# A change to a kernel

A Trainium2 kernel in raw Bass. Each change is traced through the code before it is run; then its result is given, and at the end why.

## The inputs

From the reference program:

~~~python
kernel_name = 'mk_prb_d1_jaxref_r8_f8fe02'
_drawn_inputs = setup_inputs
def setup_inputs(seed: int=0):
    np.random.seed(seed)
    _w = jnp.asarray
    def _L0_attn_setup():
        import jax, jax.numpy as jnp
        import numpy as np
        B, N, D = (2, 1024, 128)
        H = 16
        HD = D // H
        EPS = 1e-06
        def _feature_map(a):
            return jax.nn.elu(a) + 1.0
        key = jax.random.key(seed)
        ks = jax.random.split(key, 5)
        scale = 1.0 / np.sqrt(D)
        return {'x': jax.random.normal(ks[0], (B, N, D), dtype=jnp.float32), 'Wq': jax.random.normal(ks[1], (D, D), dtype=jnp.float32) * scale, 'Wk': jax.random.normal(ks[2], (D, D), dtype=jnp.float32) * scale, 'Wv': jax.random.normal(ks[3], (D, D), dtype=jnp.float32) * scale, 'Wo': jax.random.normal(ks[4], (D, D), dtype=jnp.float32) * scale}
    _L0_attn_in = _L0_attn_setup()
    def _L0_ffn_setup():
        import jax, jax.numpy as jnp
        import numpy as np
        E, D, F = (8, 128, 512)
        B, S = (4, 256)
        def _layernorm(x, g, b, eps=1e-05):
            mu = jnp.mean(x, axis=-1, keepdims=True)
            var = jnp.var(x, axis=-1, keepdims=True)
            return (x - mu) * jax.lax.rsqrt(var + eps) * g + b
        key = jax.random.key(seed)
        ks = jax.random.split(key, 5)
        return {'input_features': jax.random.normal(ks[0], (B, S, D), jnp.float32), 'centroids': jax.random.normal(ks[1], (E, D), jnp.float32) * 0.1, 'ln_g': jnp.ones((E, D), jnp.float32), 'ln_b': jnp.zeros((E, D), jnp.float32), 'w1': jax.random.normal(ks[2], (E, F, D), jnp.float32) * (1.0 / np.sqrt(D).astype(np.float32)), 'b1': jnp.zeros((E, F), jnp.float32), 'w2': jax.random.normal(ks[3], (E, D, F), jnp.float32) * (1.0 / np.sqrt(F).astype(np.float32)), 'b2': jnp.zeros((E, D), jnp.float32)}
    _L0_ffn_in = _L0_ffn_setup()
    _d = {'L0_attn_x': _L0_attn_in['x'], 'L0_attn_Wq': _L0_attn_in['Wq'], 'L0_attn_Wk': _L0_attn_in['Wk'], 'L0_attn_Wv': _L0_attn_in['Wv'], 'L0_attn_Wo': _L0_attn_in['Wo'], 'L0_ffn_centroids': _L0_ffn_in['centroids'], 'L0_ffn_ln_g': _L0_ffn_in['ln_g'], 'L0_ffn_ln_b': _L0_ffn_in['ln_b'], 'L0_ffn_w1': _L0_ffn_in['w1'], 'L0_ffn_b1': _L0_ffn_in['b1'], 'L0_ffn_w2': _L0_ffn_in['w2'], 'L0_ffn_b2': _L0_ffn_in['b2']}
    _x0 = _d['L0_attn_x']
    _d['L0_attn_x'] = jax.random.normal(jax.random.fold_in(jax.random.key(seed), 1), (16, 256, 128), dtype=_x0.dtype)
    del _x0
    return _d
def setup_inputs(seed=0):
    import zlib
    import numpy as np
    out = dict(_drawn_inputs(seed))
    spreads = {'L0_ffn_ln_g': (1.0, 0.2),
     'L0_ffn_ln_b': (0.0, 0.276),
     'L0_ffn_b1': (0.0, 0.284),
     'L0_ffn_b2': (0.0, 0.1)}
    factors = {'L0_attn_Wq': 7.135, 'L0_attn_Wk': 3.773}
    for name, (base, spread) in spreads.items():
        noise = np.random.default_rng([zlib.crc32(name.encode()), seed]).standard_normal(out[name].shape)
        drawn = base * np.exp(spread * noise) if base else spread * noise
        out[name] = jnp.asarray(drawn.astype(out[name].dtype))
    for name, factor in factors.items():
        out[name] = (out[name] * factor).astype(out[name].dtype)
    return out
~~~

## The kernel

This version passes the check below. Parts that the changes do not touch are left out, as marked.

~~~python
import concourse.bass as bass
from concourse import mybir
from contextlib import ExitStack
def linear_attention_and_routed_experts(
    nc, x_dram, wq_dram, wk_dram, wv_dram, wo_dram, cent_dram, g_dram, b_dram, w1_dram, b1_dram, w2_dram, b2_dram, out_dram,
):
    f32, bf16, i32 = mybir.dt.float32, mybir.dt.bfloat16, mybir.dt.int32
    ALU = mybir.AluOpType
    ACT = mybir.ActivationFunctionType
    AX = mybir.AxisListType
    P = 128
    NB, NS, D = x_dram.shape
    NTOK = NB * NS
    NT = NTOK // P
    TB = NS // P
    _, FC, E = b1_dram.shape
    F = FC * P
    H = 16
    HD = D // H
# ... lines 20 to 26 stand in the diff
    X_FIRST = 4
    TG = 4
# ... lines 29 to 56 stand in the diff
            return ctx.enter_context(nc.sbuf_tensor(name, shape, dt))
# ... lines 58 to 67 stand in the diff
        b1 = sb("b1", [P, FC, E])
        b2 = sb("b2", [P, E * D])
        ident = sb("ident", [P, P])
        head_mask = sb("head_mask", [P, KVW])
# ... lines 72 to 84 stand in the diff
        z = sb("z", [P, NT, ZW])
        base = sb("base", [P, NT, D])
        xnT = sb("xnT", [P, NT * P])
        stats = sb("stats", [P, 2, TC, 6])
        ms_a, ms_b = sb("ms_a", [P, 3, TC]), sb("ms_b", [P, 2, TC])
        mean = sb("mean", [P, NT])
# ... lines 91 to 94 left out
        rstd = sb("rstd", [P, NCH, 2, TC])
# ... lines 96 to 101 left out
        first = sb("first", [P, NT])
        chosen = sb("chosen", [P, E, NT], bf16)
        upto = sb("upto", [P, E * NT + 1])
# ... lines 105 to 122 stand in the diff
        q_neg, q_exp = k_neg, k_exp
        feat_q = sb("feat_q", [P, 2, TB * P])
# ... lines 125 to 127 left out
        rows = z
# ... lines 129 to 132 left out
        weight = sb("weight", [P, 2, 1])
        y_own = sb("y_own", [P, 2, D])
# ... lines 135 to 141 stand in the diff
        y_in = [sem(f"y_in{c}") for c in range(PIECES)]
        summed = sem("summed")
# ... lines 144 to 160 stand in the diff
        ht_done, ht_copied, att_done, base_ready = (sem(n) for n in ("ht_done", "ht_copied", "att_done", "base_ready"))
        turn_done, rowsT_ready, zt_ready, h_done, h_ready, y_done, y_own_ready, weight_ready, y_ready = (
            sem(n) for n in ("turn_done", "rowsT_ready", "zt_ready", "h_done", "h_ready", "y_done", "y_own_ready", "weight_ready", "y_ready"))
        block = ctx.enter_context(nc.Block())
        def wait_for(eng, s, n):
# ... lines 166 to 175 stand in the diff
            def __init__(self, eng):
                self.eng, self.loaded = eng, {}
# ... lines 178 to 182 left out
            def expert(self, s):
                v, at = self.word(s)
                return (v >> at) & 7 if at else v & 7
            def tile(self, s):
                v, at = self.word(s)
# ... lines 188 to 200 stand in the diff
            sp.dma_start(b1[:, :, :], b1_dram).then_inc(bias_in, 16)
# ... lines 202 to 210 stand in the diff
                sp.dma_start(w1_now[:, s % W1_RING, :], w1_dram[:, bass.ds(e * F, F)]).then_inc(w1_in[s % W1_RING], 16)
            sp.wait_ge(expert_ready, 1)
# ... lines 213 to 215 left out
            sp.wait_ge(y_out, 16 * NT)
            for c in range(PIECES):
                part = slice(c * TP, (c + 1) * TP)
                sp.dma_start(y_back[:, part, 0:D], y_t[:, part, :]).then_inc(y_in[c], 16)
# ... lines 220 to 231 stand in the diff
            pool.wait_ge(const_step, 3)
            g.affine_select(out=ident[:, :], in_=ident[:, :], compare_op=ALU.not_equal, fill=1.0, base=0,
                            pattern=[[-1, P]], channel_multiplier=1).then_inc(ident_ready, 1)
# ... lines 235 to 240 left out
            for col, shape in ((head_mask[:, 0:D], [0, HD]), (head_mask[:, D:KVW], [0, 1])):
                v = col.rearrange("p (h j) -> p h j", h=H)
                g.affine_select(out=v, in_=v, compare_op=ALU.is_ge, fill=0.0, base=HD - 1,
                                pattern=[[HD, H], shape], channel_multiplier=-1).then_inc(const_ready, 1)
            g.affine_select(out=before[:, :], in_=before[:, :], compare_op=ALU.is_ge, fill=0.0, base=-1,
                            pattern=[[1, P]], channel_multiplier=-1).then_inc(const_ready, 1)
            g.iota(rank_e[:, :, :], pattern=[[-1, E], [0, NT]], base=E, channel_multiplier=0, **fine).then_inc(const_ready, 1)
# ... lines 248 to 264 stand in the diff
                    out=rows[:, t, :], out_offset=None, in_=z_dram,
                    in_offset=bass.IndirectOffsetOnAxis(ap=token_at[:, t:t + 1], axis=0),
                ).then_inc(gather_in[t % AHEAD], 16)
            def scatter(t):
                pool.wait_ge(y_ready, min(t + E, NSTEP))
                g.indirect_dma_start(
                    out=y_dram, out_offset=bass.IndirectOffsetOnAxis(ap=token_at[:, t:t + 1], axis=0),
                    in_=y_rows[:, t, :], in_offset=None,
# ... lines 273 to 283 stand in the diff
            a = nc.scalar
            def sqrt_of(c):
                act.wait_ge(var_ready, c + 1)
                a.activation(std[:, c, :, :], var_e[:, c, :, :], ACT.Sqrt).then_inc(std_ready, 1)
            def copy_xnT(gr):
                act.wait_ge(xt_done, gr + 1)
                a.activation(xnT[:, gr * TG * P:(gr + 1) * TG * P], bank[gr % 2][:, :], ACT.Copy).then_inc(xnT_ready, 1)
# ... lines 291 to 294 left out
            def normalise(gr):
                act.wait_ge(rstd_ready, gr * TG // TC + 1)
# ... lines 297 to 334 stand in the diff
                exp_of_k(b, b % 2)
            def exp_of_q(b, par):
                act.wait_ge(q_done, b + 1)
                wait_for(act, q_ready, b - 1)
                a.activation(q_neg[:, par, :], bank[Q][:, 0:TB * P], ACT.Relu, scale=-1.0).then_inc(q_neg_ready, 1)
                act.wait_ge(q_neg_ready, b + 1)
                a.activation(q_exp[:, par, :], q_neg[:, par, :], ACT.Exp, scale=-1.0).then_inc(q_exp_ready, 1)
            def copy_headsT(b, par):
                act.wait_ge(ht_done, b + 1)
                a.activation(headsT[:, par, :], bank[HT][:, 0:TB * P], ACT.Copy).then_inc(ht_copied, 1)
            def hidden(s, par, e):
                act.wait_ge(h_done, s + 1)
                for c in range(FC):
                    last = a.activation(hT[:, par, c * P:(c + 1) * P], bank[2 + par][:, c * P:(c + 1) * P], ACT.Relu,
                                        bias=b1[:, c, bass.ds(e, 1)])
                last.then_inc(h_ready, 1)
# ... lines 351 to 357 stand in the diff
            steps = Steps(act)
            copy_rowsT(0)
            copy_rowsT(1)
            for s in range(NSTEP):
                if (b := batch(s, 0)) is not None:
                    exp_of_q(b, b % 2)
                if s + 2 < NT:
                    copy_rowsT(s + 2)
# ... lines 366 to 371 stand in the diff
            pe.wait_ge(ident_ready, 1)
            def transpose_x(gr):
                pe.wait_ge(xn_by_dve, gr + 1)
                pe.wait_ge(xn_by_act, gr + 1)
                wait_for(pe, xnT_ready, gr - 1)
# ... lines 377 to 405 stand in the diff
                t_.matmul(bank[RANKS][:, E * NT:2 * E * NT], ones[:, :], hot, start=True, stop=True).then_inc(ranks_done, 1)
            def tokens():
                pe.wait_ge(tile_val_ready, 2)
                for t in range(NT):
                    if t % TH == 0:
                        pe.wait_ge(lane_ready, t // TH + 1)
                    last = t_.matmul(bank[TOKENS][:, 0:2 * NT], lane_hot[:, :, t], tile_val[:, :, :, t].rearrange("p a s -> p (a s)"),
# ... lines 413 to 445 stand in the diff
                t_.matmul(bank[Q][:, 0:TB * P], wq[:, :], xnT[:, b * (TB * P):(b + 1) * (TB * P)], start=True, stop=True)\
# ... lines 447 to 452 stand in the diff
                                   start=True, stop=True)
                mm.then_inc(num_done, 1)
            def turn_heads(b, par):
                pe.wait_ge(heads_ready, b + 1)
                wait_for(pe, ht_copied, b)
                for j in range(TB):
                    mm = t_.transpose(bank[HT][:, j * P:(j + 1) * P], heads[:, par, j, :], ident[:, :])
                mm.then_inc(ht_done, 1)
            def out_project(b, par):
                pe.wait_ge(ht_copied, b + 1)
                wait_for(pe, base_ready, b)
                for j in range(TB):
                    mm = t_.matmul(bank[OUT][:, j * D:(j + 1) * D], headsT[:, par, j * P:(j + 1) * P], wo[:, :],
                                   start=True, stop=True)
                mm.then_inc(att_done, 1)
# ... lines 468 to 471 left out
            def hidden(s, par):
                pe.wait_ge(zt_ready, s + 1)
                pe.wait_ge(w1_in[s % W1_RING], 16 * (s // W1_RING + 1))
                for c in range(FC):
                    last = t_.matmul(bank[2 + par][:, c * P:(c + 1) * P], w1_now[:, s % W1_RING, c * P:(c + 1) * P], zT[:, par, :],
                                     start=True, stop=True)
                last.then_inc(h_done, 1)
            def second(s, par, e):
                pe.wait_ge(h_ready, s + 1)
                wait_for(pe, y_own_ready, s if y_bank(s) == y_bank(s - 1) else s - 1)
                for c in range(FC):
# ... lines 483 to 489 stand in the diff
            steps = Steps(pe)
            turn_rows(0)
            turn_rows(1)
            for s in range(NSTEP + 1):
# ... lines 494 to 502 left out
                    second(s - 1, (s - 1) % 2, steps.expert(s - 1))
                if (b := batch(s, 2)) is not None:
# ... lines 505 to 510 stand in the diff
            def statistics(c):
                if c < NCH:
                    dve.wait_ge(x_in[c] if c else x_first_in, 16)
                    for j in range(TC):
                        if c == 0 and j == X_FIRST:
                            dve.wait_ge(x_in[c], 16)
# ... lines 517 to 557 left out
                        yield
# ... lines 559 to 564 stand in the diff
            for c in range(NCH):
# ... lines 566 to 572 left out
            def sum_rows(c):
                part = slice(c * TC, (c + 1) * TC)
                dve.wait_ge(xn_by_act, (c + 1) * TC // TG)
                dve.wait_ge(xn_by_dve, (c + 1) * TC // TG)
                v_.tensor_tensor(base[:, part, :], x[:, part, :], xn[:, part, :], ALU.add).then_inc(sum_ready, 1)
            steps_done = [0]
            def then(ins):
                steps_done[0] += 1
                ins.then_inc(route, 1)
                dve.wait_ge(route, steps_done[0])
            ahead = upto[:, 0:E * NT].rearrange("p (e t) -> p e t", e=E)
# ... lines 584 to 591 stand in the diff
                    dve.wait_ge(const_ready, 4)
                then(v_.tensor_tensor(rt_a[:, :, part], aff.rearrange("p t e -> p e t"),
                                      aff_max[:, part].unsqueeze(1).to_broadcast([P, E, TC]), ALU.is_equal))
                then(v_.tensor_tensor(rt_b[:, :, part], rt_a[:, :, part], rank_e[:, :, part], ALU.mult))
                then(v_.tensor_reduce(first[:, part], rt_b[:, :, part].rearrange("p e t -> p t e"), AX.X, ALU.max))
                last = v_.tensor_tensor(chosen[:, :, part], rank_e[:, :, part], first[:, part].unsqueeze(1).to_broadcast([P, E, TC]), ALU.is_equal)
# ... lines 598 to 607 stand in the diff
                then(v_.tensor_tensor_scan(upto[:, 1:], ones_f[:, :], total_p, 0.0, ALU.mult, ALU.add))
                then(v_.tensor_tensor(rt_b[:, :, :], ahead, rank_p, ALU.add))
                then(v_.tensor_tensor(rt_a[:, :, :], rt_b[:, :, :], chosen[:, :, :], ALU.mult))
                then(v_.tensor_reduce(pos[:, :], rt_a[:, :, :].rearrange("p e t -> p t e"), AX.X, ALU.add))
                then(v_.tensor_scalar(pos_up[:, :], pos[:, :], -(P - 1) / 2.0, TO_TILES, ALU.add, ALU.add))
# ... lines 613 to 653 stand in the diff
            sum_rows(3)
            def features_k(b):
                dve.wait_ge(sum_ready, b * TB // TC + 1)
# ... lines 657 to 671 stand in the diff
                v_.scalar_tensor_tensor(feat_q[:, par, :], bank[Q][:, 0:TB * P], 0.0, q_exp[:, par, :], ALU.max, ALU.add)\
                  .then_inc(q_ready, 1)
            def divide(b, par, between):
                dve.wait_ge(num_done, b + 1)
                nd = bank[NUM][:, 0:TB * KVW].rearrange("p (j c) -> p j c", j=TB)
                v_.tensor_scalar(den[:, :, :], nd[:, :, D:KVW], EPS_ATT, None, ALU.add).then_inc(den_ready, 1)
# ... lines 678 to 685 left out
            def add_attention(b):
                dve.wait_ge(att_done, b + 1)
                dve.wait_ge(sum_ready, NCH)
                two = base[:, b * TB:(b + 1) * TB, :]
                v_.tensor_tensor(two, bank[OUT][:, 0:TB * D].rearrange("p (j d) -> p j d", j=TB), two, ALU.add).then_inc(base_ready, 1)
            def turned(s, par, e, tile):
                dve.wait_ge(rowsT_ready, min(s + 1, NT))
                wait_for(dve, h_done, s - 1)
                v_.tensor_scalar(zT[:, par, :], one(rowsT, tile), ln_g[:, bass.ds(e, 1)], ln_b[:, bass.ds(e, 1)],
# ... lines 695 to 703 stand in the diff
                dve.wait_ge(y_own_ready, s + 1)
                wait_for(dve, y_ready, s)
                v_.scalar_tensor_tensor(one(y_rows, tile), y_own[:, par, :], weight[:, par, :], one(y_rows, tile), ALU.mult, ALU.add)\
                  .then_inc(y_ready, 1)
# ... lines 708 to 713 stand in the diff
                if s >= 2:
# ... lines 715 to 722 left out
                add = (lambda: add_attention(done)) if done is not None else (lambda: None)
                if b is not None:
# ... lines 725 to 730 stand in the diff
                dve.wait_ge(base_ready, NB)
                v_.tensor_tensor(base[:, part, :], base[:, part, :], y_back[:, part, 0:D], ALU.add).then_inc(summed, 1)
def kernel(L0_attn_x, L0_attn_Wq, L0_attn_Wk, L0_attn_Wv, L0_attn_Wo, L0_ffn_centroids, L0_ffn_ln_g, L0_ffn_ln_b,
# ... lines 734 to 737 left out
    P = 128
    x = np.ascontiguousarray(L0_attn_x)
    w1, b1, w2 = (np.asarray(v) for v in (L0_ffn_w1, L0_ffn_b1, L0_ffn_w2))
    E, F, D = w1.shape
# ... lines 742 to 762 left out
~~~

## The check

Each version is built for the chip and then run in the instruction-level simulator with its race detector on. The run must end, and the outputs must be finite and agree with the reference within bounds. A version can fail by a data race, a semaphore race, a deadlock, NaN or inf, wrong values, a read of memory that it has not written, or a refusal by the build. The simulator fills memory that was never written with NaN and refuses most reads of bytes that still belong to an earlier tile. The race detector takes semaphore waits and drains, with what follows from them, as order. Queue order serves between TensorE's matmuls and transposes, except in the row-tile case below; on another engine it does not order a compute instruction's write after an earlier compute instruction's read, whatever the distance. It also counts as data races, when nothing orders them, two engines on one PSUM bank and 32-partition quadrant, reads included; two matmuls from different row tiles of one tiling mode into one bank and quadrant; and two Pool instructions in which different Q7 cores both read or both write the same 16 partitions, the cores being counted from each operand's start partition. A wait on an engine's compute instruction covers its earlier compute instructions. Most reads of SBUF or PSUM bytes last written under another tensor's name are refused, padding included.

## Change 1, to the kernel above

~~~diff
--- before.py
+++ after.py
@@ -20,7 +20,7 @@
     KVW = D + H
     NSTEP = NT + E - 1
     ZW = D + 4
-    Z_ALPHA, Z_RANK = D, D + 1
+    Z_ALPHA = D
     EPS_LN, EPS_ATT = 1e-5, 1e-6
     NCH = 4
     TC = NT // NCH
@@ -29,28 +29,31 @@
     XN_ACT = 1
     NG = NT // TG
     LAG = 1
-    V_BANKS = 2
-    V_EARLY, V_MID = 2, 12
+    V_BANKS = 3
+    Z_DVE = 2
+    Z_LATE = 1
+    K_EARLY = 6
+    KV_PER_BANK = 3
     KV_BANKS = 2
     KV_LAG = 3
     AHEAD = 4
     W1_RING = 4
-    HALVES = 2
-    TH = NT // HALVES
+    PARTS = 4
+    TH = NT // PARTS
     PER_WORD = 3
-    SPAN = 2
-    BEHIND = 14
+    IN_STEPS = 14
+    Q_AHEAD = 7
     PIECES = 8
     TP = NT // PIECES
     TO_TILES = 1.5 * P * 2.0 ** 23
     WORDS = NSTEP // PER_WORD
     assert D == P and TB == 2 and NSTEP == WORDS * PER_WORD and 8 * NT <= 256 and E == 8
-    x_t = x_dram.rearrange("b (j p) d -> p (b j) d", p=P)
-    out_t = out_dram.rearrange("b (j p) d -> p (b j) d", p=P)
+    x_t = x_dram.rearrange("b (p j) d -> p b j d", p=P)
+    out_t = out_dram.rearrange("b (p j) d -> p b j d", p=P)
     z_dram = nc.dram_tensor("z_rows", (NTOK, ZW), f32, kind="Internal").ap()
     y_dram = nc.dram_tensor("y_rows_out", (NTOK, D), f32, kind="Internal").ap()
-    y_t = y_dram.rearrange("(t p) d -> p t d", p=P)
-    z_t = z_dram.rearrange("(t p) d -> p t d", p=P)
+    y_t = y_dram.rearrange("(p t) d -> p t d", p=P)
+    z_t = z_dram.rearrange("(p t) d -> p t d", p=P)
     ctx = ExitStack()
     with ctx:
         def sb(name, shape, dt=f32):
@@ -58,10 +61,10 @@
         def sem(name):
             return ctx.enter_context(nc.semaphore(name))
         bank = [ctx.enter_context(nc.psum_tensor(f"bank{i}", [P, 512], f32)) for i in range(8)]
-        AFF, RANKS, TOKENS = (4, 5, 6, 7), 4, 5
+        RANKS, TOKENS, KV_EARLY, KV_LATE = 7, 4, 5, 2
         ZT, Q, NUM, HT, OUT = 0, 1, 4, 5, 7
-        wq, wk, wv, wo = (sb(n, [P, D]) for n in ("wq", "wk", "wv", "wo"))
-        cent = sb("cent", [P, E])
+        wq, wk, wo = (sb(n, [P, D]) for n in ("wq", "wk", "wo"))
+        cent_wv = sb("cent_wv", [P, E + D])
         ln_g, ln_b = sb("ln_g", [P, E]), sb("ln_b", [P, E])
         w1_now = sb("w1_now", [P, W1_RING, F])
         w2 = sb("w2", [P, E * FC * D])
@@ -72,13 +75,16 @@
         before = sb("before", [P, P], bf16)
         ones = sb("ones", [P, P], bf16)
         lane_neg = sb("lane_neg", [P, P, NT], bf16)
+        lane_row = sb("lane_row", [P, P], bf16)
         tile_start = sb("tile_start", [P, NT, NT], bf16)
+        start_row = sb("start_row", [P, NT], bf16)
         tile_no = sb("tile_no", [P, NT], bf16)
         part_no = sb("part_no", [P, 1])
         rank_e = sb("rank_e", [P, E, NT])
         ones_f = sb("ones_f", [P, E * NT])
         reach = sb("reach", [P, NSTEP, E - 1])
         step_8 = sb("step_8", [1, NSTEP])
+        step_pos = sb("step_pos", [P, NSTEP])
         place_in_word = sb("place_in_word", [1, PER_WORD])
         x = sb("x", [P, NT, D])
         xn = sb("xn", [P, NT, D])
@@ -105,18 +111,18 @@
         pos = sb("pos", [P, NT])
         pos_up = sb("pos_up", [P, NT])
         lo_neg, hi = sb("lo_neg", [P, NT], bf16), sb("hi", [P, NT], bf16)
-        lane_hot = sb("lane_hot", [P, P, NT], bf16)
+        lane_hot = lane_neg
         tile_hot = sb("tile_hot", [P, NT, NT], bf16)
         tile_val = sb("tile_val", [P, 2, NT, NT], bf16)
         tok_c = sb("tok_c", [P, 2, NT])
         token_at = sb("token_at", [P, NT], i32)
         starts = sb("starts", [P, E - 1])
         past = sb("past", [P, NSTEP, E - 1])
-        ex_f, ex_rank = sb("ex_f", [P, NSTEP]), sb("ex_rank", [P, NSTEP])
+        ex_f, row_pos, row_ex, own = (sb(n, [P, NSTEP]) for n in ("ex_f", "row_pos", "row_ex", "own"))
         code = sb("code", [1, NSTEP])
         code_p = sb("code_p", [1, NSTEP])
         word_f, word = sb("word_f", [1, WORDS]), sb("word", [1, WORDS], i32)
-        v_all = sb("v_all", [P, NT, KVW])
+        v_all = sb("v_all", [P, NT, E + KVW])
         feat_k = x
         kv_all = sb("kv_all", [P, NB, KVW])
         k_neg, k_exp = (sb(n, [P, 2, TB * P]) for n in ("k_neg", "k_exp"))
@@ -135,7 +141,7 @@
         y_rows = sb("y_rows", [P, NT, D])
         x_first_in = sem("x_first_in")
         x_in = [sem(f"x_in{c}") for c in range(NCH)]
-        cent_in, small_in, bias_in, attw_in, w2_in = (sem(n) for n in ("cent_in", "small_in", "bias_in", "attw_in", "w2_in"))
+        cent_wv_in, small_in, bias_in, attw_in, w2_in = (sem(n) for n in ("cent_wv_in", "small_in", "bias_in", "attw_in", "w2_in"))
         w1_in = [sem(f"w1_in{i}") for i in range(W1_RING)]
         z_out = sem("z_out")
         gather_in = [sem(f"gather_in{i}") for i in range(AHEAD)]
@@ -144,17 +150,20 @@
         out_done = sem("out_done")
         y_out = sem("y_out")
         const_step, const_ready, ident_ready = sem("const_step"), sem("const_ready"), sem("ident_ready")
-        aug_ready, y_zeroed = sem("aug_ready"), sem("y_zeroed")
+        aug_ready, y_zeroed, rows_ready, lane_full, starts_full = (
+            sem(n) for n in ("aug_ready", "y_zeroed", "rows_ready", "lane_full", "starts_full"))
         stat_done, chain, var_ready, std_ready = sem("stat_done"), sem("chain"), sem("var_ready"), sem("std_ready")
         xn_by_dve, xn_by_act, z_ready, rstd_ready = sem("xn_by_dve"), sem("xn_by_act"), sem("z_ready"), sem("rstd_ready")
-        xt_done, xnT_ready, aff_done = sem("xt_done"), sem("xnT_ready"), sem("aff_done")
+        z_by_dve = sem("z_by_dve")
+        xt_done, xnT_ready = sem("xt_done"), sem("xnT_ready")
         route, max_ready, sig_exp, chosen_ready, meta_ready = (
             sem(n) for n in ("route", "max_ready", "sig_exp", "chosen_ready", "meta_ready"))
         ranks_done, tok_done, index_ready, expert_ready = (sem(n) for n in ("ranks_done", "tok_done", "index_ready", "expert_ready"))
-        rank_read, lane_ready, tile_val_ready = sem("rank_read"), sem("lane_ready"), sem("tile_val_ready")
+        lane_ready, tile_val_ready, own_ready = sem("lane_ready"), sem("tile_val_ready"), sem("own_ready")
         v_done, v_copied = sem("v_done"), sem("v_copied")
         k_done, k_neg_ready, k_exp_ready, k_ready, kv_done, kv_ready = (
             sem(n) for n in ("k_done", "k_neg_ready", "k_exp_ready", "k_ready", "kv_done", "kv_ready"))
+        kv_early = sem("kv_early")
         sum_ready = sem("sum_ready")
         q_done, q_neg_ready, q_exp_ready, q_ready = (sem(n) for n in ("q_done", "q_neg_ready", "q_exp_ready", "q_ready"))
         num_done, den_ready, rden_ready, heads_ready = (sem(n) for n in ("num_done", "den_ready", "rden_ready", "heads_ready"))
@@ -166,10 +175,9 @@
             if n > 0:
                 eng.wait_ge(s, n)
         def y_bank(s):
-            return 6 if s < SPAN * NB + 2 else 6 + s % 2
+            return 6 if s < IN_STEPS + 4 else 6 + s % 2
         def batch(s, stage):
-            b, at = divmod(s - stage, SPAN)
-            return b if at == 0 and 0 <= b < NB else None
+            return s - stage if 0 <= s - stage < IN_STEPS else None
         def one(v, i):
             return v[:, bass.ds(i, 1), 0:D].rearrange("p a d -> p (a d)")
         class Steps:
@@ -188,13 +196,16 @@
                 return (v >> (at + 3)) & 31
         @block.sync
         def _(sp):
-            sp.dma_start(x[:, 0:X_FIRST, :], x_t[:, 0:X_FIRST, :]).then_inc(x_first_in, 16)
+            def load_x(first_t, last_t):
+                pairs = slice(first_t // TB, last_t // TB)
+                return sp.dma_start(x[:, first_t:last_t, :].rearrange("p (b j) d -> p b j d", j=TB), x_t[:, pairs, :, :])
+            load_x(0, X_FIRST).then_inc(x_first_in, 16)
             for c in range(NCH):
-                first_t = X_FIRST if c == 0 else c * TC
-                sp.dma_start(x[:, first_t:(c + 1) * TC, :], x_t[:, first_t:(c + 1) * TC, :]).then_inc(x_in[c], 16)
+                load_x(X_FIRST if c == 0 else c * TC, (c + 1) * TC).then_inc(x_in[c], 16)
                 if c == 0:
-                    sp.dma_start(cent[:, :], cent_dram).then_inc(cent_in, 16)
-            for dst, src in ((wv, wv_dram), (wk, wk_dram), (wq, wq_dram), (wo, wo_dram)):
+                    sp.dma_start(cent_wv[:, 0:E], cent_dram).then_inc(cent_wv_in, 16)
+                    sp.dma_start(cent_wv[:, E:E + D], wv_dram).then_inc(cent_wv_in, 16)
+            for dst, src in ((wk, wk_dram), (wq, wq_dram), (wo, wo_dram)):
                 sp.dma_start(dst[:, :], src).then_inc(attw_in, 16)
             for dst, src in ((ln_g, g_dram), (ln_b, b_dram)):
                 sp.dma_start(dst[:, :], src).then_inc(small_in, 16)
@@ -202,9 +213,11 @@
             sp.dma_start(b2[:, :], b2_dram.rearrange("e d -> (e d)").partition_broadcast(P)).then_inc(bias_in, 16)
             sp.dma_start(w2[:, :], w2_dram).then_inc(w2_in, 16)
             sp.wait_ge(aug_ready, 2)
-            sp.wait_ge(meta_ready, 2)
+            sp.wait_ge(meta_ready, 1)
             for c in range(NCH):
-                sp.wait_ge(z_ready, (c + 1) * TC // TG)
+                sp.wait_ge(z_ready, min((c + 1) * TC // TG, NG - Z_DVE))
+                if c == NCH - 1:
+                    sp.wait_ge(z_by_dve, Z_DVE)
                 sp.dma_start(z_t[:, c * TC:(c + 1) * TC, :], z[:, c * TC:(c + 1) * TC, :]).then_inc(z_out, 16)
             def fetch_w1(s, e):
                 wait_for(sp, h_done, s - W1_RING + 1)
@@ -220,12 +233,15 @@
             for c in range(PIECES):
                 part = slice(c * TP, (c + 1) * TP)
                 sp.wait_ge(summed, c + 1)
-                sp.dma_start(out_t[:, part, :], base[:, part, :]).then_inc(out_done, 16)
+                sp.dma_start(out_t[:, c * TP // TB:(c + 1) * TP // TB, :, :],
+                             base[:, part, :].rearrange("p (b j) d -> p b j d", j=TB)).then_inc(out_done, 16)
             sp.wait_ge(out_done, 16 * PIECES)
         @block.gpsimd
         def _(pool):
             g = nc.gpsimd
             fine = {"allow_small_or_imprecise_dtypes": True}
+            g.iota(lane_row[:, :], pattern=[[-1, P]], base=0, channel_multiplier=0, **fine).then_inc(rows_ready, 1)
+            g.iota(start_row[:, :], pattern=[[P, NT]], base=0, channel_multiplier=0, **fine).then_inc(rows_ready, 1)
             g.memset(ident[:, :], 0.0).then_inc(const_step, 1)
             g.memset(head_mask[:, :], 1.0).then_inc(const_step, 1)
             g.memset(before[:, :], 1.0).then_inc(const_step, 1)
@@ -248,17 +264,15 @@
             g.memset(ones[:, :], 1.0).then_inc(const_ready, 1)
             g.memset(ones_f[:, :], 1.0).then_inc(const_ready, 1)
             g.memset(upto[:, 0:1], 0.0).then_inc(const_ready, 1)
-            g.iota(part_no[:, :], pattern=[[0, 1]], base=0, channel_multiplier=1, **fine).then_inc(const_ready, 1)
+            g.iota(part_no[:, :], pattern=[[0, 1]], base=0, channel_multiplier=NT, **fine).then_inc(const_ready, 1)
             g.iota(tile_no[:, :], pattern=[[1, NT]], base=0, channel_multiplier=0, **fine).then_inc(const_ready, 1)
-            g.iota(tile_start[:, :, :], pattern=[[P, NT], [0, NT]], base=0, channel_multiplier=0, **fine).then_inc(const_ready, 1)
-            g.iota(lane_neg[:, :, :], pattern=[[-1, P], [0, NT]], base=0, channel_multiplier=0, **fine).then_inc(const_ready, 1)
             g.iota(reach[:, :, :], pattern=[[P, NSTEP], [-P, E - 1]], base=0, channel_multiplier=0, **fine).then_inc(const_ready, 1)
             g.iota(step_8[:, :], pattern=[[8, NSTEP]], base=0, channel_multiplier=0, **fine).then_inc(const_ready, 1)
+            g.iota(step_pos[:, :], pattern=[[P, NSTEP]], base=0, channel_multiplier=1, **fine).then_inc(const_ready, 1)
             for j in range(PER_WORD):
                 g.memset(place_in_word[:, j:j + 1], float(256 ** j)).then_inc(const_ready, 1)
-            g.memset(v_all[:, :, D:KVW], 1.0).then_inc(aug_ready, 1)
-            g.memset(z[:, :, Z_RANK + 1:ZW], 0.0).then_inc(aug_ready, 1)
-            g.memset(y_rows[:, :, :], 0.0).then_inc(y_zeroed, 1)
+            g.memset(v_all[:, :, E + D:E + KVW], 1.0).then_inc(aug_ready, 1)
+            g.memset(z[:, :, Z_ALPHA + 1:ZW], 0.0).then_inc(aug_ready, 1)
             def gather(t):
                 wait_for(pool, gather_in[t % AHEAD], 16 * (t // AHEAD))
                 g.indirect_dma_start(
@@ -273,11 +287,21 @@
                 ).then_inc(y_out, 16)
             pool.wait_ge(z_out, 16 * NCH)
             pool.wait_ge(index_ready, 1)
-            for t in range(NT):
+            gather(0)
+            for t in range(1, Q_AHEAD):
+                pool.wait_ge(k_ready, min(2 * t - 1, NB - K_EARLY))
                 gather(t)
-                if t >= BEHIND:
-                    scatter(t - BEHIND)
-            for t in range(NT - BEHIND, NT):
+            for s in range(NSTEP):
+                if s >= E + 1:
+                    scatter(s - E - 1)
+                else:
+                    pool.wait_ge(h_done, s + 1)
+                    gather(Q_AHEAD + s)
+                t = Q_AHEAD + E + 1 + s
+                if t < NT:
+                    wait_for(pool, y_done, s)
+                    gather(t)
+            for t in range(NSTEP - E - 1, NT):
                 scatter(t)
         @block.scalar
         def _(act):
@@ -297,38 +321,52 @@
                 for t in range(gr * TG, gr * TG + XN_ACT):
                     last = scaled_tile(xn, t, 0)
                 last.then_inc(xn_by_act, 1)
+            def expand_lanes():
+                act.wait_ge(rows_ready, 1)
+                a.activation(lane_neg[:, :, :], lane_row[:, :].unsqueeze(2).to_broadcast([P, P, NT]), ACT.Copy).then_inc(lane_full, 1)
             def twice_normalised(gr):
                 for t in range(gr * TG, (gr + 1) * TG):
                     last = scaled_tile(z, t, 1)
                 last.then_inc(z_ready, 1)
             def copy_v(b):
                 act.wait_ge(v_done, b + 1)
-                a.activation(v_all[:, TB * b:TB * (b + 1), 0:D],
-                             bank[2 + b % V_BANKS][:, 0:TB * D].rearrange("p (j d) -> p j d", j=TB), ACT.Copy).then_inc(v_copied, 1)
+                a.activation(v_all[:, TB * b:TB * (b + 1), 0:E + D],
+                             bank[2 + b % V_BANKS][:, 0:TB * (E + D)].rearrange("p (j d) -> p j d", j=TB), ACT.Copy).then_inc(v_copied, 1)
+            expand_lanes()
             sqrt_of(0)
             normalise(0)
             normalise(1)
             twice_normalised(0)
             sqrt_of(1)
-            for gr in range(NG):
-                copy_xnT(gr)
+            for gr in range(NG + LAG):
+                if gr < NG:
+                    copy_xnT(gr)
                 if gr + 2 < NG:
                     normalise(gr + 2)
+                for j in range(TG // TB):
+                    if gr >= LAG:
+                        copy_v((gr - LAG) * TG // TB + j)
                 if gr % 2 and (gr + 3) // 2 < NCH:
                     sqrt_of((gr + 3) // 2)
                     if (gr + 3) // 2 == NCH - 1:
                         a.activation(warm[:, :], mean[:, 0:1], ACT.Exp, scale=0.0)
-                if gr + 1 < NG - 1:
+                if gr + 1 < NG - Z_DVE - Z_LATE:
                     twice_normalised(gr + 1)
+            for gr in range(NG - Z_DVE - Z_LATE, NG - Z_DVE):
+                twice_normalised(gr)
             act.wait_ge(max_ready, NCH)
             a.activation(alpha_e[:, :], aff_max[:, :], ACT.Exp, scale=-1.0).then_inc(sig_exp, 1)
-            twice_normalised(NG - 1)
-            for b in range(NB):
-                copy_v(b)
             def exp_of_k(b, par):
                 act.wait_ge(k_done, b + 1)
-                wait_for(act, k_ready, b - 1)
+                if b < K_EARLY:
+                    act.wait_ge(sum_ready, b * TB // TC + 1)
+                    wait_for(act, kv_early, b - 1)
+                else:
+                    wait_for(act, kv_early, K_EARLY)
+                    wait_for(act, k_ready, b - 1 - K_EARLY)
                 a.activation(k_neg[:, par, :], bank[par][:, 0:TB * P], ACT.Relu, scale=-1.0).then_inc(k_neg_ready, 1)
+                if b < K_EARLY:
+                    a.activation(feat_k[:, TB * b:TB * (b + 1), :].rearrange("p j d -> p (j d)"), bank[par][:, 0:TB * P], ACT.Relu)
                 act.wait_ge(k_neg_ready, b + 1)
                 a.activation(k_exp[:, par, :], k_neg[:, par, :], ACT.Exp, scale=-1.0).then_inc(k_exp_ready, 1)
             for b in range(NB):
@@ -351,7 +389,7 @@
             def copy_rowsT(t):
                 act.wait_ge(turn_done, t + 1)
                 a.activation(rowsT[:, t, :], bank[ZT][:, 0:P], ACT.Copy).then_inc(rowsT_ready, 1)
-            act.wait_ge(k_ready, NB)
+            act.wait_ge(k_ready, NB - K_EARLY)
             act.wait_ge(sum_ready, NCH)
             act.wait_ge(bias_in, 16 * 2)
             act.wait_ge(expert_ready, 1)
@@ -366,6 +404,11 @@
                 hidden(s, s % 2, steps.expert(s))
                 if (b := batch(s, 2)) is not None:
                     copy_headsT(b, b % 2)
+            for i in range(NB - IN_STEPS + 2):
+                if IN_STEPS + i < NB:
+                    exp_of_q(IN_STEPS + i, (IN_STEPS + i) % 2)
+                if i >= 2:
+                    copy_headsT(IN_STEPS + i - 2, (IN_STEPS + i) % 2)
         @block.tensor
         def _(pe):
             t_ = nc.tensor
@@ -377,29 +420,25 @@
                 for j in range(TG):
                     last = t_.transpose(bank[gr % 2][:, j * P:(j + 1) * P], xn[:, gr * TG + j, :], ident[:, :])
                 last.then_inc(xt_done, 1)
-            def affinities(gr):
-                pe.wait_ge(xnT_ready, gr + 1)
-                for t in range(gr * TG, (gr + 1) * TG):
-                    last = t_.matmul(bank[AFF[t // TC]][:, t % TC * E:(t % TC + 1) * E], xnT[:, t * P:(t + 1) * P], cent[:, :],
-                                     start=True, stop=True)
-                last.then_inc(aff_done, 1)
             def values(b):
+                pe.wait_ge(xnT_ready, TB * b // TG + 1)
                 wait_for(pe, v_copied, b - V_BANKS + 1)
                 for j in range(TB):
                     t = TB * b + j
-                    last = t_.matmul(bank[2 + b % V_BANKS][:, j * D:(j + 1) * D], xnT[:, t * P:(t + 1) * P], wv[:, :],
+                    last = t_.matmul(bank[2 + b % V_BANKS][:, j * (E + D):(j + 1) * (E + D)], xnT[:, t * P:(t + 1) * P], cent_wv[:, :],
                                      start=True, stop=True)
                 last.then_inc(v_done, 1)
             for gr in range(NG):
                 transpose_x(gr)
                 if gr == LAG:
-                    pe.wait_ge(cent_in, 16)
-                if gr >= LAG:
-                    affinities(gr - LAG)
-            for gr in range(NG - LAG, NG):
-                affinities(gr)
+                    pe.wait_ge(cent_wv_in, 16 * 2)
+                for b in range((gr - LAG) * TG // TB, (gr - LAG + 1) * TG // TB):
+                    if b >= 0:
+                        values(b)
+            for b in range((NG - LAG) * TG // TB, NB):
+                values(b)
             def ranks():
-                pe.wait_ge(const_ready, 16)
+                pe.wait_ge(const_ready, 6)
                 pe.wait_ge(chosen_ready, 1)
                 hot = chosen[:, :, :].rearrange("p e t -> p (e t)")
                 t_.matmul(bank[RANKS][:, 0:E * NT], before[:, :], hot, start=True, stop=True)
@@ -413,33 +452,45 @@
                                      start=(t == 0), stop=(t == NT - 1))
                 last.then_inc(tok_done, 1)
             def project_k(b):
-                wait_for(pe, k_ready, b - 1)
+                pe.wait_ge(xnT_ready, NG)
+                if b < K_EARLY + 2:
+                    wait_for(pe, k_exp_ready, b - 1)
+                else:
+                    pe.wait_ge(k_ready, b - 1 - K_EARLY)
                 for j in range(TB):
                     t = TB * b + j
                     last = t_.matmul(bank[b % 2][:, j * P:(j + 1) * P], xnT[:, t * P:(t + 1) * P], wk[:, :], start=True, stop=True)
                 last.then_inc(k_done, 1)
+            def keys_values_early(b):
+                pe.wait_ge(k_exp_ready, b + 1)
+                wait_for(pe, v_copied, b + 1)
+                at = b % KV_PER_BANK * KVW
+                for j in range(TB):
+                    for part, feat in enumerate((feat_k[:, TB * b + j, :], k_exp[:, b % 2, j * P:(j + 1) * P])):
+                        last = t_.matmul(bank[KV_EARLY + b // KV_PER_BANK][:, at:at + KVW], feat, v_all[:, TB * b + j, E:E + KVW],
+                                         start=(j == 0 and part == 0), stop=(j == TB - 1 and part == 1))
+                last.then_inc(kv_early, 1)
             def keys_values(b):
-                pe.wait_ge(k_ready, b + 1)
-                wait_for(pe, kv_ready, b - KV_BANKS + 1)
+                pe.wait_ge(k_ready, b - K_EARLY + 1)
+                wait_for(pe, kv_ready, b - KV_BANKS + 1 if b >= K_EARLY + KV_BANKS else 0)
                 for j in range(TB):
-                    last = t_.matmul(bank[6 + b % KV_BANKS][:, 0:KVW], feat_k[:, TB * b + j, :], v_all[:, TB * b + j, :],
+                    last = t_.matmul(bank[KV_LATE + b % KV_BANKS][:, 0:KVW], feat_k[:, TB * b + j, :], v_all[:, TB * b + j, E:E + KVW],
                                      start=(j == 0), stop=(j == TB - 1))
                 last.then_inc(kv_done, 1)
-            pe.wait_ge(attw_in, 16 * 4)
-            for b in range(V_EARLY):
-                values(b)
+            pe.wait_ge(attw_in, 16 * 3)
+            pe.wait_ge(aug_ready, 1)
+            project_k(0)
+            project_k(1)
+            pe.wait_ge(v_copied, NB)
             ranks()
-            for b in range(V_EARLY, V_MID):
-                values(b)
+            for b in range(K_EARLY):
+                keys_values_early(b)
+                project_k(b + 2)
             tokens()
-            for b in range(V_MID, NB):
-                values(b)
-            pe.wait_ge(aug_ready, 2)
-            pe.wait_ge(v_copied, NB)
-            for i in range(NB + KV_LAG):
+            for i in range(K_EARLY + 2, NB + KV_LAG):
                 if i < NB:
                     project_k(i)
-                if i >= KV_LAG:
+                if i - KV_LAG >= K_EARLY:
                     keys_values(i - KV_LAG)
             def project_q(b):
                 wait_for(pe, q_ready, b)
@@ -447,6 +498,7 @@
                   .then_inc(q_done, 1)
             def num(b, par):
                 pe.wait_ge(q_ready, b + 1)
+                pe.wait_ge(kv_ready, NB)
                 wait_for(pe, heads_ready, b)
                 for j in range(TB):
                     mm = t_.matmul(bank[NUM][:, j * KVW:(j + 1) * KVW], feat_q[:, par, j * P:(j + 1) * P], kv_all[:, b, :],
@@ -483,7 +535,6 @@
                     last = t_.matmul(bank[y_bank(s)][:, 0:D], hT[:, par, c * P:(c + 1) * P],
                                      w2[:, bass.ds(e * (FC * D) + c * D, D)], start=(c == 0), stop=(c == FC - 1))
                 last.then_inc(y_done, 1)
-            pe.wait_ge(kv_ready, NB)
             pe.wait_ge(index_ready, 1)
             pe.wait_ge(w2_in, 16)
             pe.wait_ge(expert_ready, 1)
@@ -505,6 +556,16 @@
                     turn_heads(b, b % 2)
                 if (b := batch(s, 3)) is not None:
                     out_project(b, b % 2)
+            for i in range(NB - IN_STEPS + 3):
+                b = IN_STEPS + i
+                if b < NB:
+                    project_q(b)
+                if 0 <= b - 1 - IN_STEPS and b - 1 < NB:
+                    num(b - 1, (b - 1) % 2)
+                if 0 <= b - 2 - IN_STEPS and b - 2 < NB:
+                    turn_heads(b - 2, b % 2)
+                if 0 <= b - 3 - IN_STEPS and b - 3 < NB:
+                    out_project(b - 3, (b - 3) % 2)
         @block.vector
         def _(dve):
             v_ = nc.vector
@@ -559,6 +620,9 @@
             def finish(work):
                 for _ in work:
                     pass
+            v_.memset(y_rows[:, :, :], 0.0).then_inc(y_zeroed, 1)
+            dve.wait_ge(rows_ready, 2)
+            v_.tensor_copy(tile_start[:, :, :], start_row[:, :].unsqueeze(2).to_broadcast([P, NT, NT])).then_inc(starts_full, 1)
             finish(statistics(0))
             filling = statistics(1)
             moments(0, filling)
@@ -584,8 +648,8 @@
             rank_p = bank[RANKS][:, 0:E * NT].rearrange("p (e t) -> p e t", e=E)
             def choose(c):
                 part = slice(c * TC, (c + 1) * TC)
-                aff = bank[AFF[c]][:, 0:TC * E].rearrange("p (t e) -> p t e", t=TC)
-                dve.wait_ge(aff_done, (c + 1) * TC // TG)
+                aff = v_all[:, part, 0:E]
+                dve.wait_ge(v_copied, (c + 1) * TC // TB)
                 v_.tensor_reduce(aff_max[:, part], aff, AX.X, ALU.max).then_inc(max_ready, 1)
                 dve.wait_ge(max_ready, c + 1)
                 if c == 0:
@@ -598,10 +662,14 @@
                 if c == NCH - 1:
                     last.then_inc(chosen_ready, 1)
             def weights():
-                v_.tensor_copy(z[:, :, Z_RANK:Z_RANK + 1], first[:, :].unsqueeze(2)).then_inc(meta_ready, 1)
                 dve.wait_ge(sig_exp, 1)
                 then(v_.tensor_scalar(alpha_1[:, :], alpha_e[:, :], 1.0, None, ALU.add))
                 v_.reciprocal(z[:, :, Z_ALPHA:Z_ALPHA + 1], alpha_1[:, :].unsqueeze(2)).then_inc(meta_ready, 1)
+            def twice_normalised(gr):
+                for t in range(gr * TG, (gr + 1) * TG):
+                    c, j = t // TC, t % TC
+                    last = v_.tensor_scalar(z[:, t, 0:D], x[:, t, :], mean[:, t:t + 1], rstd[:, c, 1, j:j + 1], ALU.subtract, ALU.mult)
+                last.then_inc(z_by_dve, 1)
             def positions():
                 dve.wait_ge(ranks_done, 1)
                 total_p = bank[RANKS][:, E * NT:2 * E * NT]
@@ -613,41 +681,51 @@
                 v_.tensor_scalar(hi[:, :], pos_up[:, :], -TO_TILES, None, ALU.add)
                 then(v_.scalar_tensor_tensor(lo_neg[:, :], pos_up[:, :], -TO_TILES, pos[:, :], ALU.add, ALU.subtract))
             def hot_tiles():
-                dve.wait_ge(const_ready, 16)
+                dve.wait_ge(const_ready, 8)
+                dve.wait_ge(starts_full, 1)
                 then(v_.tensor_tensor(tile_hot[:, :, :], tile_start[:, :, :], hi[:, :].unsqueeze(1).to_broadcast([P, NT, NT]), ALU.is_equal))
                 v_.tensor_scalar(tile_val[:, 0, :, :], tile_hot[:, :, :], part_no[:, :], None, ALU.mult).then_inc(tile_val_ready, 1)
                 v_.tensor_tensor(tile_val[:, 1, :, :], tile_hot[:, :, :], tile_no[:, :].unsqueeze(1).to_broadcast([P, NT, NT]), ALU.mult)\
                   .then_inc(tile_val_ready, 1)
             def hot_lanes():
-                for h in range(HALVES):
+                dve.wait_ge(lane_full, 1)
+                for h in range(PARTS):
                     part = slice(h * TH, (h + 1) * TH)
                     v_.tensor_tensor(lane_hot[:, :, part], lane_neg[:, :, part], lo_neg[:, part].unsqueeze(1).to_broadcast([P, P, TH]),
                                      ALU.is_equal).then_inc(lane_ready, 1)
             def slot_tokens():
                 dve.wait_ge(tok_done, 1)
                 then(v_.tensor_copy(tok_c[:, :, :], bank[TOKENS][:, 0:2 * NT].rearrange("p (a s) -> p a s", a=2)))
-                v_.scalar_tensor_tensor(token_at[:, :], tok_c[:, 1, :], float(P), tok_c[:, 0, :], ALU.mult, ALU.add).then_inc(index_ready, 1)
+                v_.tensor_tensor(token_at[:, :], tok_c[:, 1, :], tok_c[:, 0, :], ALU.add).then_inc(index_ready, 1)
             def staircase():
+                dve.wait_ge(const_ready, 14)
                 then(v_.tensor_scalar(starts[:, :], upto[:, NT:(E - 1) * NT + 1:NT], float(NTOK - 1), None, ALU.min))
                 then(v_.tensor_tensor(past[:, :, :], reach[:, :, :], starts[:, :].unsqueeze(1).to_broadcast([P, NSTEP, E - 1]), ALU.is_gt))
                 then(v_.tensor_reduce(ex_f[:, :], past[:, :, :], AX.X, ALU.add))
-                v_.tensor_scalar(ex_rank[:, :], ex_f[:, :], -1.0, float(E), ALU.mult, ALU.add)
                 then(v_.scalar_tensor_tensor(code[:, :], ex_f[0:1, :], -7.0, step_8[:, :], ALU.mult, ALU.add))
                 then(v_.tensor_tensor(code_p[:, :].rearrange("p (w j) -> p w j", j=PER_WORD),
                                       code[:, :].rearrange("p (w j) -> p w j", j=PER_WORD),
                                       place_in_word[:, :].unsqueeze(1).to_broadcast([1, WORDS, PER_WORD]), ALU.mult))
                 then(v_.tensor_reduce(word_f[:, :], code_p[:, :].rearrange("p (w j) -> p w j", j=PER_WORD), AX.X, ALU.add))
                 v_.tensor_copy(word[:, :], word_f[:, :]).then_inc(expert_ready, 1)
+            def owners():
+                then(v_.scalar_tensor_tensor(row_pos[:, :], ex_f[:, :], -float(P), step_pos[:, :], ALU.mult, ALU.add))
+                then(v_.tensor_tensor(past[:, :, :], row_pos[:, :].unsqueeze(2).to_broadcast([P, NSTEP, E - 1]),
+                                      upto[:, NT:(E - 1) * NT + 1:NT].unsqueeze(1).to_broadcast([P, NSTEP, E - 1]), ALU.is_ge))
+                then(v_.tensor_reduce(row_ex[:, :], past[:, :, :], AX.X, ALU.add))
+                v_.tensor_tensor(own[:, :], row_ex[:, :], ex_f[:, :], ALU.is_equal).then_inc(own_ready, 1)
             choose(0)
-            sum_rows(0)
             choose(1)
-            sum_rows(1)
+            for gr in range(NG - Z_DVE, NG):
+                twice_normalised(gr)
             choose(2)
             choose(3)
+            sum_rows(0)
+            positions()
             weights()
-            positions()
             hot_tiles()
             hot_lanes()
+            sum_rows(1)
             staircase()
             slot_tokens()
             sum_rows(2)
@@ -657,15 +735,23 @@
                 dve.wait_ge(k_exp_ready, b + 1)
                 v_.scalar_tensor_tensor(feat_k[:, TB * b:TB * (b + 1), :].rearrange("p j d -> p (j d)"), bank[b % 2][:, 0:TB * P], 0.0,
                                         k_exp[:, b % 2, :], ALU.max, ALU.add).then_inc(k_ready, 1)
+            def mask_kv_early(i):
+                some = slice(i * KV_PER_BANK, (i + 1) * KV_PER_BANK)
+                dve.wait_ge(kv_early, (i + 1) * KV_PER_BANK)
+                v_.tensor_tensor(kv_all[:, some, :], bank[KV_EARLY + i][:, 0:KV_PER_BANK * KVW].rearrange("p (b c) -> p b c", c=KVW),
+                                 head_mask[:, :].unsqueeze(1).to_broadcast([P, KV_PER_BANK, KVW]), ALU.mult).then_inc(kv_ready, KV_PER_BANK)
             def mask_kv(b):
-                dve.wait_ge(kv_done, b + 1)
-                v_.tensor_tensor(kv_all[:, b, :], bank[6 + b % KV_BANKS][:, 0:KVW], head_mask[:, :], ALU.mult).then_inc(kv_ready, 1)
-            dve.wait_ge(z_ready, NG)
-            for i in range(NB + KV_LAG + 1):
+                dve.wait_ge(kv_done, b - K_EARLY + 1)
+                v_.tensor_tensor(kv_all[:, b, :], bank[KV_LATE + b % KV_BANKS][:, 0:KVW], head_mask[:, :], ALU.mult).then_inc(kv_ready, 1)
+            dve.wait_ge(z_ready, NG - Z_DVE)
+            for i in range(K_EARLY, NB + KV_LAG + 1):
                 if i < NB:
                     features_k(i)
-                if i > KV_LAG:
+                if i < K_EARLY + K_EARLY // KV_PER_BANK:
+                    mask_kv_early(i - K_EARLY)
+                if i - KV_LAG - 1 >= K_EARLY:
                     mask_kv(i - KV_LAG - 1)
+            owners()
             def features_q(b, par):
                 dve.wait_ge(q_exp_ready, b + 1)
                 wait_for(dve, num_done, b - 1)
@@ -695,9 +781,8 @@
                                  ALU.mult, ALU.add).then_inc(zt_ready, 1)
             def result(s, par, e, tile):
                 dve.wait_ge(y_done, s + 1)
-                v_.tensor_scalar(weight[:, par, :], rows[:, bass.ds(tile, 1), Z_RANK:Z_RANK + 1].rearrange("p a d -> p (a d)"),
-                                 ex_rank[:, s:s + 1], rows[:, bass.ds(tile, 1), Z_ALPHA:Z_ALPHA + 1].rearrange("p a d -> p (a d)"),
-                                 ALU.is_equal, ALU.mult).then_inc(weight_ready, 1)
+                v_.tensor_tensor(weight[:, par, :], own[:, s:s + 1], rows[:, bass.ds(tile, 1), Z_ALPHA:Z_ALPHA + 1].rearrange("p a d -> p (a d)"),
+                                 ALU.mult).then_inc(weight_ready, 1)
                 v_.tensor_tensor(y_own[:, par, :], bank[y_bank(s)][:, 0:D], b2[:, bass.ds(e * D, D)], ALU.add).then_inc(y_own_ready, 1)
             def accumulate(s, par, tile):
                 dve.wait_ge(weight_ready, s + 1)
@@ -708,6 +793,7 @@
             dve.wait_ge(small_in, 16 * 2)
             dve.wait_ge(bias_in, 16 * 2)
             dve.wait_ge(y_zeroed, 1)
+            dve.wait_ge(own_ready, 1)
             steps = Steps(dve)
             turned(0, 0, steps.expert(0), steps.tile(0))
             for s in range(NSTEP + 2):
@@ -725,6 +811,16 @@
                     divide(b, b % 2, add)
                 else:
                     add()
+            def nothing():
+                pass
+            for i in range(NB - IN_STEPS + 3):
+                b = IN_STEPS + i
+                if b < NB:
+                    features_q(b, b % 2)
+                if 0 <= b - 1 - IN_STEPS and b - 1 < NB:
+                    divide(b - 1, (b - 1) % 2, nothing)
+                if 0 <= b - 3 - IN_STEPS and b - 3 < NB:
+                    add_attention(b - 3)
             for c in range(PIECES):
                 part = slice(c * TP, (c + 1) * TP)
                 dve.wait_ge(y_in[c], 16)
~~~

### Trace

1. Hunks in diff order.
 - Constants: V_BANKS 3, Z_DVE 2, Z_LATE 1, K_EARLY 6, PARTS 4 (TH 8), IN_STEPS 14, Q_AHEAD 7. Z_RANK goes.
 - DRAM views of x, out, z and y become partition-major.
 - PSUM: RANKS 7, TOKENS 4, KV_EARLY 5 and 6, KV_LATE 2 and 3. `cent` and `wv` become `cent_wv`.
 - SBUF: `lane_row`, `start_row`, `step_pos`, `own` and others are added, `lane_hot = lane_neg`, and `v_all` widens to 152 columns.
 - Semaphores: rows_ready, lane_full, starts_full, z_by_dve, own_ready and kv_early arrive. rank_read and aff_done go.
 - SP: load_x, the cent_wv loads, the z waits and the output view.
 - Pool: two row iotas, fewer const_ready increments, and a new gather/scatter schedule.
 - ACT: expand_lanes, copy_v inside the group loop, early exp_of_k, and a tail for q and headsT.
 - PE: values merged with affinities, keys_values_early, a kv_ready wait in num, and a tail.
 - DVE: y_rows memset, tile_start copy, choose from v_all, z groups 6 and 7, owners, mask_kv_early, new weight, and a tail.

2. Sizes: NB=16, NT=32, TB=2, TC=8, NG=8, NSTEP=39, KVW=144. A values bank holds 2·136=272 fp32 and an early KV bank holds 3·144=432. Both fit in 512. The lane alias saves 8192 bytes per partition, against about 1 KiB for `v_all` and small rows, so SBUF shrinks.

3. Layout. Row p·32+t of z_dram is tile t, partition p. `part_no` has multiplier 32 and `tile_no` is t, so `token_at` = 32p+t. Both parts are exact in bf16 (32·127 needs 7 bits). x and out use the same `(p j)` split, and attention sums over a batch, so the permutation is harmless.

4. const_ready. head_mask gives 2, before 3, rank_e 4, ones 5, ones_f 6, upto 7, part_no 8, tile_no 9, reach 10, step_8 11, step_pos 12, and the three places 15. Is `pe.wait_ge(const_ready, 6)` too low for DVE's read of upto[:,0], 8 too low for tile_no, and 14 too low for the last place? PE first runs `pe.wait_ge(aug_ready, 1)`. That is the v_all memset, which follows every const_ready instruction on Pool. ranks() comes after it and DVE waits `ranks_done` before positions, hot_tiles, staircase and owners. The order carries over, so this closes.

5. Values pipeline. PE gr=1 does values 0 and 1. b=3 waits v_copied 1 and takes bank 2 again. ACT gr=1 runs copy_xnT(1), normalise(3), copy_v(0), copy_v(1), sqrt_of(2), twice_normalised(2). Nothing there needs a later PE item. At gr=8 it copies 14 and 15. DVE choose(3) waits v_copied 16, which arrives.

6. z groups 6 and 7 on DVE read rstd chunk 3. choose(1) waited v_copied 8, which comes after ACT's normalise(6) and its rstd_ready 4. The order exists. SP waits z_ready 2, 4, 6, 6 and z_by_dve 2, while ACT produces 6. Closed.

7. feat_k is x. ACT writes tiles 0..11 after sum_ready 1 or 2. Its own earlier reads in twice_normalised(0..2) precede copy_v(15), which DVE waited for before sum_rows(0). The write after read is ordered.

8. Early KV. project_k(2) waits k_exp_ready 1, after both ACT reads of bank 0. exp_of_k(2) waits kv_early 1, so k_exp[0] is free. mask_kv_early adds 3 at kv_early 3 and 3 at kv_early 6. keys_values(8) waits kv_ready 7 = 6+1, and mask_kv(6) supplies the last one. project_k(8) waits k_ready 1, which is features_k(6). No cycle. The Trainium skill says compute semaphores step by 1 while this steps by 3. The same total results, and whether the builder objects is not shown.

9. Banks reused by the steps. keys_values(15) made PE wait k_ready 10, so banks 0 and 1 are free for turn_rows and project_q. hidden(0) writes bank 2 after zt_ready, which follows all mask_kv calls on DVE. Bank 6 follows through h_ready.

10. Owners. row_pos = 128(s−ex)+p. The number of starts at or below it is the row's expert. Equality with ex_f replaces the rank test, and `past` is rewritten only after a waited reduce. Closed.

11. Pool schedule by hand. gather(0) runs, then t=1..6 wait k_ready 1, 3, 5, 7, 9, 10 and gather. That makes seven gathers. The step loop follows at s=0: `if s >= E + 1` is false, so Pool waits h_done 1 and runs gather(7). It waits gather_in[3] ≥ 16, which gather(3) gives.

12. Still at s=0, `t = Q_AHEAD + E + 1 + s` = 16, which is below NT. `wait_for(pool, y_done, 0)` waits for nothing, then gather(16) runs. Is its own ring wait satisfiable? `wait_for(pool, gather_in[t % AHEAD], 16 * (t // AHEAD))` is gather_in[0] ≥ 64. Only gathers with t%4=0 increment that semaphore. Issued so far are t=0 and t=4, so its ceiling is 32.

13. Who could supply the other 32? gather(8) is issued at s=1 and gather(12) at s=5, both on this same Pool queue behind the wait. The gather body holds the only increment printed, and the queue cannot pass its own wait. Pool stops for ever at gather(16).

14. Could the schedule avoid this? The `t = ...` lines stand at loop level, not inside the scatter branch, so s=0 takes them unconditionally. In the old loop t rose by one, so 16·(t//4) always counted issued gathers. Step 0 breaks that.

15. Consequence. Rows of tile 8 never arrive, no scatter is issued, and SP's `sp.wait_ge(y_out, 16 * NT)` never passes. The tails of q batches 14 and 15 keep the same order on PE, ACT and DVE and add nothing sooner.

16. Weighing. The only certain fault is the out-of-order gather against a per-slot count: 64 required, 32 possible, on every schedule. The races examined in steps 4 to 9 close. The increment by 3 is a minor build risk. The forecast is a hang at Pool's gather(16).

Verdict before the run: it deadlocks (chance of passing: 2 in 100).

### Result

The version deadlocked.

~~~text
DeadlockException: Deadlock detected!
simulate(): machine quiescent with 7 timeline(s) still parked — deadlock:
  Core 0: PL waits for an instruction of its own.
  Core 0: PL is stuck at I-652 (RegisterMove, just before kernel.py:278): gather_in0 (Sem115) is 32 and must be >= 64. PL I-653 (DMACopy, kernel.py:278) would add 16, but comes 1 instruction after this wait, on the same engine; 5 more instructions would add to it.
  Core 0: SP is stuck at I-205 (RegisterAlu, just before kernel.py:224): h_done (Sem186) is 6 and must be >= 7. PE I-3191 (Matmult, kernel.py:528) would add 1, but comes 6 instructions after I-3184, where PE is stuck; 32 more instructions would add to it.
  Core 0: DVE is stuck at I-5575 (TensorScalarPtr, kernel.py:763): num_done (Sem175) is 5 and must be >= 6. PE I-3196 (Matmult, kernel.py:504) would add 1, but comes 9 instructions after I-3184, where PE is stuck; 10 more instructions would add to it.
  Core 0: ACT is stuck at I-1360 (Activation, kernel.py:391): turn_done (Sem183) is 8 and must be >= 9. PE I-3185 (Matmult, kernel.py:523) would add 1, but comes 1 instruction after I-3184, where PE is stuck; 23 more instructions would add to it.
  Core 0: PE is stuck at I-3184 (EventSemaphore, just before kernel.py:523): gather_in0 (Sem115) is 32 and must be >= 48. PL I-653 (DMACopy, kernel.py:278) would add 16, but comes 1 instruction after I-652, where PL is stuck; 5 more instructions would add to it.
~~~

## Trying a fix

Step 12 found this fault: Pool's `gather_in0` at 32 against 64 is gather(16)'s own ring wait, and PE's 48 is tile 8. The repair must issue tiles in rising order, so each step past E gathers `Q_AHEAD + s`, starting at 16.

~~~diff
--- before.py
+++ after.py
@@ -298,6 +298,6 @@
                     pool.wait_ge(h_done, s + 1)
                     gather(Q_AHEAD + s)
-                t = Q_AHEAD + E + 1 + s
-                if t < NT:
+                t = Q_AHEAD + s
+                if s >= E + 1 and t < NT:
                     wait_for(pool, y_done, s)
                     gather(t)
~~~

Steps 0 to 8 gather tiles 7 to 15, and steps 9 to 24 gather 16 to 31, once each, so every ring count is reachable. Gather(7+s) waits at most for y_done s and y_ready s-1, while its tile is likely turned near step s+5, so no cycle appears. The remaining risk is a fault in the later steps or the tails of batches 14 and 15, which the hang hid; their printed counts and bank reuse close. Chance of passing: 84 in 100.

The patched version passed the check.

The pass bears out that ascending issue ends the hang, and the check found no second fault behind it; the patched version was not run on a chip. The patch cures, but gives up the second gather of steps 0 to 8.

"each step past E gathers `Q_AHEAD + s`" is false: gathering stops at tile 31, s=24. "Gather(7+s) waits at most for y_done s" is false too: steps 0 to 8 wait for `h_done, s + 1`. "The repair must issue tiles in rising order" asks too much: only the tiles of one residue modulo `AHEAD` must rise. That no cycle appears and that the tails close rests partly on lines left out: the body of `turn_rows`, part of PE's and DVE's step loops and part of `divide`.

## Why change 1 failed

The rule comes from the code: `16 * (t // AHEAD)` counts the earlier tiles of t's residue, so `gather(t)` can pass only after all of them have been issued. The old loop's ascending t protected this.

A chip would hang too (not run): Pool's sequencer would wait on a count that only its own later DMAs can raise. The Trainium skill's page on debugging hangs names unsatisfiable semaphore waits as a cause.

The trace in hindsight. Steps 12 and 13 decided it, and they hold.

Step 8 left open whether `.then_inc(kv_ready, KV_PER_BANK)` builds. The failing version reached simulation and the patched version passed with that line, so builder and simulator accept it; that settles nothing about the chip. The pass also supports the closures in steps 4 to 9 as far as the checker goes. Step 9's remark on bank 6 through h_ready was stated without quoted lines. Read as a total, step 2's "about 1 KiB" is low: `v_all` adds 1024 bytes per partition and the small rows 788; SBUF still shrinks.

To carry over. When a change reorders indexed issues on one queue, and each issue waits for a per-slot count that only this queue raises and that is computed from its index, list the issue order by hand and compare each required count with the increments already issued at that point.
